# A change to a kernel

A Trainium2 kernel in raw Bass. Each change is traced through the code before it is run; then its result is given, and at the end why.

## The inputs

From the reference program:

~~~python
kernel_name = 'mk_decoder_preln_d1_seqx_r4_06ee3f'
~~~

The reference program's inputs, by name, type and shape:

~~~text
x: float32 [2, 1024, 256]
ctx_1024: float32 [2, 77, 256]
mask_BxS2_ik0: int32 [2, 77]
L0_attn_W_in: float32 [256, 4096]
L0_attn_b_in: float32 [4096]
L0_attn_W_out: float32 [1024, 256]
L0_attn_b_out: float32 [256]
L0_xattn_Wq: float32 [256, 256]
L0_xattn_bq: float32 [256]
L0_xattn_Wk: float32 [256, 256]
L0_xattn_bk: float32 [256]
L0_xattn_Wv: float32 [256, 256]
L0_xattn_bv: float32 [256]
L0_xattn_Wo: float32 [256, 256]
L0_xattn_bo: float32 [256]
L0_ffn_gate_w: float32 [8, 256]
L0_ffn_rms_w: float32 [256]
L0_ffn_W1: float32 [8, 704, 256]
L0_ffn_W2: float32 [8, 704, 256]
L0_ffn_W3: float32 [8, 256, 704]
~~~

## The kernel

This version passes the check below. Parts that the changes do not touch are left out, as marked.

~~~python
from contextlib import ExitStack
import concourse.bass as bass
from concourse import mybir
ALU = mybir.AluOpType
ACT = mybir.ActivationFunctionType
AX = mybir.AxisListType
F32 = mybir.dt.float32
F32R = mybir.dt.float32r
BF16 = mybir.dt.bfloat16
U32 = mybir.dt.uint32
P = 128
B, T, D = 2, 1024, 256
H, DH = 16, 64
DC = D // P
NT = B * T // P
SB = T // P
HALF = T // 2
# ... lines 18 to 28 left out
KC = 77
# ... lines 30 to 33 left out
XROWS = tuple(min(P, XK - P * j) for j in range(XCH))
HEAD0 = tuple(P * j // KC for j in range(XCH))
HEADS = tuple((P * j + XROWS[j] - 1) // KC - HEAD0[j] + 1 for j in range(XCH))
XSLOT = tuple(sum(HEADS[:j]) for j in range(XCH + 1))
LOGITS = ((0, 0, 0, 6), (1, 0, 6, 2), (1, 2, 8, 4), (2, 0, 12, 4))
LBANKS = ((0, 0, 6), (1, 6, 6), (2, 12, 4))
E, DE = 8, 704
NC = -(-DE // P)
DEL = DE - (NC - 1) * P
ET = NT + E
ES = 2 * ET
TT = 2 * P
W_PIECES = 3
NEG = -1e9
C_ID, C_SQ, C_ONES, C_SK, C_HM, C_IOTA, C_UNIT, C_VM, C_W = 0, 128, 256, 320, 322, 330, 338, 339, 339 + XSLOT[-1]
R_TRI, R_ONES, R_POS, R_TILE, R_STEP = 0, P, 2 * P, 3 * P, 3 * P + ES
R_EXCL = R_STEP + SB
# ... lines 51 to 57 stand in the diff
    for h in range(2):
        r = slice(h * DH, (h + 1) * DH)
        c[r, C_SK + h] = 1.0
    c[:, C_SQ:C_SQ + P] = 0.25
    c[:, C_ONES:C_ONES + DH] = 1.0
    c[np.arange(P), C_HM + np.arange(P) // XD] = 1.0
    c[:, C_IOTA:C_IOTA + E] = np.arange(E)
# ... lines 65 to 69 left out
def router_constants(np):
    c = np.zeros((P, R_W), np.float32)
    c[:, R_TRI:R_TRI + P] = np.triu(np.ones((P, P)), 1)
    c[:, R_ONES:R_ONES + P] = 1.0
    c[:, R_POS:R_POS + P] = np.arange(P)
    c[:, R_TILE:R_TILE + ES] = np.arange(ES)
    c[:, R_STEP:R_STEP + SB] = np.arange(SB) * TT
    c[:, R_STEP] = -1.0
    c[:, R_EXCL:R_EXCL + 9 * E] = np.tril(np.ones((9, E)), -1).reshape(-1)
# ... lines 79 to 85 stand in the diff
        def sb(name, shape, dt=F32):
            return ctx.enter_context(nc.sbuf_tensor(name, shape, dt))
        def psum(name, shape, dt=F32):
            return ctx.enter_context(nc.psum_tensor(name, shape, dt))
        def sem(name):
            return ctx.enter_context(nc.semaphore(name))
        ps_s = psum("ps_s", [P, 2, T])
# ... lines 93 to 100 stand in the diff
        stats = sb("stats", [P, NT, 6])
        mean_var = sb("mean_var", [P, NT, 2])
        std = sb("std", [P, NT])
# ... lines 104 to 123 left out
        wts = sb("wts", [P, 2, SB, T])
# ... lines 125 to 171 left out
        w_full = sb("w_full", [P, 2, NT, E])
# ... lines 173 to 176 left out
        def take(n):
            room_at[0] += n
            return room[:, room_at[0] - n:room_at[0]]
# ... lines 180 to 182 left out
        rc = take(R_W)
# ... lines 184 to 186 left out
        w3_sb = take(2 * W3).rearrange("p (s n d) -> p s n d", s=2, n=NC)
        y_in = qk[:, 0:2 * D].rearrange("p (s d) -> p s d", s=2)
# ... lines 189 to 195 left out
        w3_long = [x[:, W3_AT:W3_AT + (NC - 1) * D].rearrange("p (n d) -> p n d", d=D) for x in (x_hi_flat, x_lo_flat)]
        w3_short = [x[DEL:P, 0:D] for x in wqk_flat]
        h_four = [v[:].rearrange("p (n t) -> p n t", t=TT) for v in (k_hi, k_lo)]
        h_two = [v.rearrange("p (n t) -> p n t", t=TT) for v in wvg_flat]
        h_all = x_sb.rearrange("p n d -> p (n d)")[:, 0:NC * TT].rearrange("p (n t) -> p n t", t=TT)
        s_up = [rinv[:, 0:2 * TT], rinv[:, 2 * TT:4 * TT], qk_sq[:, 0:2 * TT]]
        def h_part(j, n):
# ... lines 203 to 209 stand in the diff
        over = take(E * SB).rearrange("p (e n) -> p e n", e=E)
        nt_e = take(E)
        ex_t = take(9 * E).rearrange("p (k e) -> p k e", e=E)
        starts = take(9)
        st128 = take(E)
# ... lines 215 to 221 stand in the diff
        flat = (v_aug[:].rearrange("p a b t -> p (a b t)"), vg[:].rearrange("p a t -> p (a t)"))
        oh_lo = [v[:, 0:NT * P // 2].bitcast(BF16).rearrange("p (n s) -> p n s", s=P) for v in flat]
        oh_hi = [v[:, 0:NT * ES].bitcast(BF16).rearrange("p (n j e) -> p n j e", j=2, e=ES) for v in (norms, qk)]
        flat_o, flat_h = (v[:].rearrange("p a t -> p (a t)") for v in (o_step, head_rows))
        OW = 3 * NT * ES // 2
        oh_w = [v.bitcast(BF16).rearrange("p (j n e) -> p j n e", j=3, e=ES) for v in (flat_o[:, 0:OW], flat_h[:, 2 * T - OW:])]
        w_parts = sb("w_parts", [P, 3, 2 * NT], BF16)
        w_rest = sb("w_rest", [P, 2, 2 * NT])
        w_slot = sb("w_slot", [P, ES])
        tok_put = sb("tok_put", [P, 2], U32)
        tab_i = sb("tab_i", [P, 2 * ET + 10], mybir.dt.int32)
        slot_i = sb("slot_i", [P, 2 * NT], U32)
        hl_i = sb("hl_i", [P, 4 * NT], U32)
        tok_i = sb("tok_i", [P, ES], U32)
        tok_now = sb("tok_now", [P, 2], U32)
        names = ("x_in", "xb_in", "cst_in", "c_in", "fill_s", "fill_ok", "xnb_ok", "max8_ok", "at_ok", "stats_ok", "aggr_ok", "std_ok", "rstd_ok", "xn_ok", "tr_ok", "xnt_ok",
# ... lines 238 to 242 left out
                 "ht_in", "ht_odd", "y_mm", "pt_mm", "xt_mm", "avx_mm", "q_mm", "ot_mm", "lg_mm", "out_mm", "yt_mm", "gl_mm",
                 "x1_ok", "st_ok", "mv_ok", "xn2_ok", "xnt2_ok", "ptd_ok", "den_ok", "o_ok", "qt_ok", "ot_ok", "l_ok",
                 "lmax_ok", "x2_ok", "st2_ok", "mv2_ok", "xin_ok", "y_ok", "yt_ok", "gl_ok", "yr_out",
# ... lines 246 to 253 stand in the diff
        C_IN, CTX_IN, CST_IN = 16 * (4 + 1 + 4 + 1 + 1), 16 * 3 * DC, 16 * (1 + 8)
        xn = [wts[:, 0, a:a + 2, :].rearrange("p a (b d) -> p (a b) d", d=D) for a in (0, 6)]
        TILES_AT = 2 * ET + E + 1
        block = ctx.enter_context(nc.Block())
        @block.sync
        def _(sp):
# ... lines 260 to 273 left out
            def store_pair(p):
                sp.wait_ge(S_.x_in, 16)
                sp.wait_ge(S_.h_ok, p + 1)
                sp.dma_start(h_t[bass.ds(p, 1)].rearrange("a p t -> p (a t)"), o_raw[:]).then_inc(S_.h_out, 16)
# ... lines 278 to 280 left out
                    src = b_in[k // 2, (k % 2) * DH:(k % 2 + 1) * DH]
                    sp.dma_start(b_all[h * DH:(h + 1) * DH, k], src).then_inc(S_.cst_in, 16)
# ... lines 283 to 290 stand in the diff
            sp.dma_start(b_qk_x[:], b_cols).then_inc(S_.c_in, 16)
            for k in range(4):
# ... lines 293 to 330 left out
            sp.dma_start(rc, r_consts).then_inc(S_.rc_in, 16)
# ... lines 332 to 335 left out
            def load_tile(src, par):
                sp.dma_start(h_tile[:, par], src).then_inc((S_.ht_in, S_.ht_odd)[par], 16)
            def store_rows(i):
                sp.wait_ge(S_.x_in, 16)
                sp.wait_ge(S_.y_ok, i + 1)
                sp.dma_start(y_rows[bass.ds(i * P, P)], y_n).then_inc(S_.yr_out, 16)
# ... lines 342 to 344 left out
                sp.dma_start(acc[bass.ds(i * P, P)], base_rows).then_inc(S_.ab_out, 16)
            def load_expert(e, slot):
                for k, w in enumerate((w1, w2)):
                    sp.dma_start(w12[:, slot, k], w[bass.ds(e, 1)].rearrange("e (c p) n -> p (e c) n", p=P)).then_inc(S_.e_in, 16)
                sp.dma_start(w3_sb[:, slot, 0:NC - 1], w3[bass.ds(e, 1), 0:(NC - 1) * P].rearrange(
                    "e (n p) d -> p (e n) d", p=P)).then_inc(S_.e_in, 16)
                sp.dma_start(w3_sb[DEL:P, slot, NC - 1], w3[bass.ds(e, 1), (NC - 1) * P:DE].rearrange(
                    "e p d -> p (e d)")).then_inc(S_.e_in, 16)
# ... lines 353 to 379 left out
            tiles = sp.value_load(tab_i[0:1, TILES_AT:TILES_AT + 1], min_val=NT - 3, max_val=ET - 3) + 3
# ... lines 381 to 386 left out
        def _(pe):
# ... lines 388 to 606 left out
            def logits(i, n, m0, m1):
# ... lines 608 to 613 left out
                for m, (bank, at, h, heads) in enumerate(LOGITS[m0:m1], m0):
                    c, h0 = h // HPC, h % HPC
                    rhs = k_blk[:, bass.ds(((i >> 3) & 1) * DC + c, 1), h0:h0 + heads, :].rearrange("p a h k -> p (a h k)")
                    at = (bank % 2) * HALF + at * KC
# ... lines 618 to 620 left out
            def turn_p(i, g, n):
# ... lines 622 to 628 left out
                for j in range(4 * g, min(4 * g + 4, XCH)):
                    at = (g % 2) * HALF + (j % 4) * P
# ... lines 631 to 721 left out
            rank = ps_s[:, 0, 0:(NT + 1) * E]
            a_flat = a17.rearrange("p n e -> p (n e)")
            pe.matmul(rank, sums[:, 0:P], a_flat, start=True, stop=True)
            for j in range(1, NT + 1):
# ... lines 726 to 733 stand in the diff
            def turn_in(k, n):
                for q in (S_.yg_even, S_.yg_odd):
                    pe.wait_ge(q, 16 * (k + 1))
                if n >= 1:
                    pe.wait_ge(S_.ytt_ok, 2 * k)
                for half in range(2):
                    for c in range(DC):
                        mm = pe.transpose(ps_o[:, c * TT + half * P:c * TT + (half + 1) * P], y_in[:, half, c * P:(c + 1) * P], ident)
                mm.then_inc(S_.yt2_mm, 1)
# ... lines 743 to 749 left out
            def up_gate(k, g, n):
                if g == 0:
                    pe.wait_ge(S_.ytt_ok, 2 * k + 2)
                pe.wait_ge(S_.wlo_ok, W_PIECES * k + g + 1)
                if n >= 1:
                    pe.wait_ge(S_.hm_ok, W_PIECES * (k - 1) + g + 1)
                if g < 2:
                    for j in range(2):
                        for kind in range(2):
                            out = ps_s[:, g, kind * HALF + j * TT:kind * HALF + (j + 1) * TT]
                            mm = hidden(k, out, [lambda c, w=w: w[g][:, kind, c, j * P:(j + 1) * P] for w in w_wide])
                else:
                    for kind in range(2):
                        hidden(k, ps_p[:, kind * HALF:kind * HALF + TT], [lambda c, w=w: w[:, kind, c] for w in w_fifth])
                    mm = hidden(k, ps_p[:, TT:2 * TT], [lambda c, w=w: w[:, c].rearrange("p k n -> p (k n)") for w in w_both])
                mm.then_inc(S_.ug_mm, 1)
            def down(k, n):
# ... lines 767 to 773 stand in the diff
                    for at, j in enumerate(order):
                        r = slice(DEL, P) if j == NC - 1 else slice(0, P)
                        h_hi, h_lo = (h_part(v, j)[r, half * P:(half + 1) * P] for v in range(2))
                        w_hi, w_lo = (w3_short if j == NC - 1 else [w[:, j] for w in w3_long])
# ... lines 778 to 801 stand in the diff
            tiles = pe.value_load(tab_i[0:1, TILES_AT:TILES_AT + 1], min_val=NT - 3, max_val=ET - 3) + 3
            turn_in(0, 0)
            expert_tile(0, 0)
            expert_tile(1, 1)
# ... lines 806 to 812 stand in the diff
            dve.memset(eps_d[:], EPS_D)
            dve.memset(eps_ln[:], EPS_LN)
# ... lines 815 to 853 left out
            def copy_q(n):
# ... lines 855 to 857 left out
                dve.tensor_scalar(q32[:], ps_p[:], bias(0, n), -2.0, ALU.add, ALU.mult).then_inc(S_.q_ok, 1)
            def copy_k(n):
# ... lines 860 to 863 left out
                dve.tensor_scalar(k32[:], src, bias(1, n), None, ALU.add).then_inc(S_.k_cp, 1)
# ... lines 865 to 877 left out
            def copy_k2(n):
                dve.wait_ge(S_.k2_mm, n + 1)
                dve.tensor_copy(k2[:], ps_o[:, 0:NB] if isinstance(n, int) and n == 0 else ps_s[:, 0, 0:NB]).then_inc(S_.k2_ok, 1)
            def copy_vt(n):
                dve.wait_ge(S_.v_proj, n + 1)
                dve.tensor_scalar(v_t[:], ps_p[:], bias(2, n), None, ALU.add).then_inc(S_.vt_ok, 1)
# ... lines 884 to 934 left out
            def context():
# ... lines 936 to 958 left out
                for b in range(B):
                    for j in range(XCH):
                        rows, at = XROWS[j], slice(XSLOT[j], XSLOT[j + 1])
# ... lines 962 to 1061 left out
            def mask_max(i, n):
                m = mask_f[:, bass.ds((i >> 3) & 1, 1), :]
                def mask(r):
# ... lines 1065 to 1068 left out
                    at = (bank % 2) * HALF
# ... lines 1070 to 1189 left out
            dve.tensor_tensor(a17[:, 0:NT], w_full[:, 0], w_full[:, 1], ALU.add).then_inc(S_.a_ok, 1)
            dve.wait_ge(S_.pe_ok, 1)
            dve.tensor_scalar(pw[:, 2], pw[:, 1], 1.0, None, ALU.add).then_inc(S_.pw_ok, 1)
# ... lines 1193 to 1195 left out
            dve.tensor_tensor(pw[:, 4], pw[:, 3], pw[:, 1], ALU.mult).then_inc(S_.pw_ok, 1)
            dve.wait_ge(S_.rc_in, 16)
            dve.wait_ge(S_.rank_mm, 1)
            dve.tensor_tensor(over, ps_s[:, 0, NT * E:(NT + 1) * E].unsqueeze(2).broadcast_to([P, E, SB]),
                              rc[:, R_STEP:R_STEP + SB].unsqueeze(1).broadcast_to([P, E, SB]), ALU.is_gt).then_inc(S_.rt_ok, 1)
            dve.wait_ge(S_.rt_ok, 1)
            dve.tensor_reduce(nt_e, over, AX.X, ALU.add).then_inc(S_.rt_ok, 1)
            dve.wait_ge(S_.rt_ok, 2)
            dve.tensor_tensor(ex_t, nt_e.unsqueeze(1).broadcast_to([P, 9, E]),
                              rc[:, R_EXCL:R_EXCL + 9 * E].rearrange("p (k e) -> p k e", e=E), ALU.mult).then_inc(S_.rt_ok, 1)
            dve.wait_ge(S_.rt_ok, 3)
# ... lines 1207 to 1233 stand in the diff
            dve.tensor_scalar(hl_i[:, 2 * NT:], slot_i[:], P - 1, None, ALU.bitwise_and).then_inc(S_.hl_ok, 1)
            dve.wait_ge(S_.hl_ok, 1)
# ... lines 1236 to 1261 stand in the diff
            dve.wait_ge(S_.wp_ok, 1)
            dve.tensor_tensor(w_rest[:, 0], w_all, w_parts[:, 0], ALU.subtract).then_inc(S_.wp_ok, 1)
            dve.wait_ge(S_.wp_ok, 2)
# ... lines 1265 to 1270 stand in the diff
                dve.tensor_tensor(one_hot, rc[:, R_TILE:R_TILE + ES].unsqueeze(1).broadcast_to([P, NT, ES]),
                                  hl_f[:, k * NT:(k + 1) * NT].unsqueeze(2).broadcast_to([P, NT, ES]),
                                  ALU.is_equal).then_inc(S_.wp_ok, 1)
                dve.wait_ge(S_.wp_ok, 5 + 2 * k)
                for j in (1, 2):
                    q = dve.tensor_tensor(oh_w[k][:, j], one_hot,
                                          w_parts[:, j, k * NT:(k + 1) * NT].unsqueeze(2).broadcast_to([P, NT, ES]), ALU.mult)
                q.then_inc(S_.wp_ok, 1)
                dve.wait_ge(S_.wp_ok, 6 + 2 * k)
# ... lines 1280 to 1286 stand in the diff
                    dve.wait_ge(S_.wslot_ok, j)
                    dve.tensor_tensor(w_slot[:], w_slot[:], part[:, j], ALU.add).then_inc(S_.wslot_ok, 1)
            def raw_parts(slot, g):
                raw12 = w12[:, bass.ds(slot, 1)].rearrange("p s k c n -> p (s k) c n")
                if g < 2:
                    return ((raw12[:, :, :, g * TT:(g + 1) * TT], [w[g] for w in w_wide]),)
                return ((raw12[:, :, :, 4 * P:5 * P], w_fifth), (raw12[:, :, :, 5 * P:], [w.rearrange("p c k n -> p k c n") for w in w_both]))
            def low_parts(k, slot, g):
                dve.wait_ge(S_.whi_ok, W_PIECES * k + g + 1)
                for raw12, (hi, lo) in raw_parts(slot, g):
                    low = dve.tensor_tensor(lo, raw12, hi.bitcast(F32), ALU.subtract)
                low.then_inc(S_.wlo_ok, 1)
            def low_down(k, slot):
                dve.wait_ge(S_.w3h_ok, k + 1)
                raw3 = w3_sb[:, bass.ds(slot, 1)].rearrange("p s n d -> p (s n) d")
                dve.tensor_tensor(w3_long[1], raw3[:, 0:NC - 1], w3_long[0].bitcast(F32), ALU.subtract)
                dve.tensor_tensor(w3_short[1], raw3[DEL:P, NC - 1], w3_short[0].bitcast(F32), ALU.subtract).then_inc(S_.w3l_ok, 1)
            def slot_of(k):
                return dve.value_load(tab_i[0:1, bass.ds(ET + k, 1)], min_val=0, max_val=1)
            def copy_in(k):
                dve.wait_ge(S_.yt2_mm, k + 1)
                hi, lo = (y[:, bass.ds(k & 1, 1)].rearrange("p a c t -> p (a c t)") for y in (y_hi, y_lo))
                dve.tensor_copy(hi, ps_o[:, 0:HALF]).then_inc(S_.ytt_ok, 1)
                dve.wait_ge(S_.ytt_ok, 2 * k + 1)
                dve.tensor_tensor(lo, ps_o[:, 0:HALF], hi.bitcast(F32), ALU.subtract).then_inc(S_.ytt_ok, 1)
            def gated(k, g, n):
                dve.wait_ge(S_.silu_ok, W_PIECES * k + g + 1)
                if n >= 1:
                    dve.wait_ge(S_.hlo_ok, 2 * (k - 1) + (2 if g == 2 else 1))
                if g < 2:
                    dve.tensor_tensor(h_all[:, 2 * g:2 * g + 2].rearrange("p n t -> p (n t)"), s_up[g], ps_s[:, g, HALF:],
                                      ALU.mult).then_inc(S_.hm_ok, 1)
                else:
                    dve.tensor_tensor(h_all[:, 4], s_up[2][:, 0:TT], ps_p[:, HALF:HALF + TT], ALU.mult)
                    dve.tensor_tensor(h_all[DEL:P, 5], s_up[2][DEL:P, TT:], ps_p[DEL:P, TT:2 * TT], ALU.mult).then_inc(S_.hm_ok, 1)
            def low_hidden(k, part):
                dve.wait_ge(S_.hh_ok, 2 * k + part + 1)
# ... lines 1324 to 1332 stand in the diff
                    low_parts(k + 1, slot_next, 0)
                if n == 1:
                    read_slot_weights()
                gated(k, 1, n)
                if not last:
# ... lines 1338 to 1353 stand in the diff
            weigh_slots(0)
            expert_tile(0, 0)
            expert_tile(1, 1)
            tiles = dve.value_load(tab_i[0:1, TILES_AT:TILES_AT + 1], min_val=NT - 3, max_val=ET - 3) + 3
            with dve.Fori(2, tiles - 1) as k:
# ... lines 1359 to 1361 left out
        def _(act):
# ... lines 1363 to 1367 left out
            def turned_high(k):
# ... lines 1369 to 1371 left out
                act.activation(xn_hi[:, c, n * HALF:(n + 1) * HALF], src, ACT.Copy).then_inc(S_.xh_ok, 1)
# ... lines 1373 to 1380 left out
            act.activation(k_hi[:], k_step[:], ACT.Copy).then_inc(S_.hi_ok, 1)
            def chunk(start, end):
                return wts[:, :, start:end, :].rearrange("p h b t -> p h (b t)")
            def rows_log(n):
# ... lines 1385 to 1387 left out
                act.activation(rinv[:], ps_p[:], ACT.Ln, bias=eps_d[:, 0:1]).then_inc(S_.rln_ok, 1)
            def rows_inverse(n):
                act.wait_ge(S_.rln_ok, n + 1)
                act.activation(rinv[:], rinv[:], ACT.Exp, scale=-1.0).then_inc(S_.r_ok, 1)
# ... lines 1392 to 1398 left out
            def weights(n, first):
                act.preload_act_table_set("natural_log_exp_and_others")
                for c, (start, end) in enumerate(LOGS):
# ... lines 1402 to 1404 left out
                    act.activation(chunk(start, end), chunk(start, end), ACT.Exp, scale=-2.0).then_inc(S_.w_ok, 1)
# ... lines 1406 to 1416 left out
            def probs_t(i, g, n):
# ... lines 1418 to 1421 left out
                act.activation(p_t[:, j0:j1, :].rearrange("p j t -> p (j t)"), ps_p[:, 0:(j1 - j0) * P],
                               ACT.Copy).then_inc(S_.pta_ok, 1)
            def rstd_of(i, src, dst, scale, eps, logged, ready):
                act.activation(dst, src, ACT.Ln, bias=eps[:, 0:1], scale=scale).then_inc(logged, 1)
                act.wait_ge(logged, i + 1)
                act.activation(dst, dst, ACT.Exp, scale=-0.5).then_inc(ready, 1)
# ... lines 1428 to 1462 left out
            def silu(k, g, n):
                act.wait_ge(S_.ug_mm, W_PIECES * k + g + 1)
                if n >= 1:
                    act.wait_ge(S_.hm_ok, W_PIECES * (k - 1) + g + 1)
                if g < 2:
                    act.activation(s_up[g], ps_s[:, g, 0:HALF], ACT.Silu).then_inc(S_.silu_ok, 1)
                else:
                    act.activation(s_up[2][:, 0:TT], ps_p[:, 0:TT], ACT.Silu)
                    act.activation(s_up[2][DEL:P, TT:], ps_p[0:DEL, TT:2 * TT], ACT.Silu).then_inc(S_.silu_ok, 1)
            def high_parts(k, slot, g, n):
                if n >= 1:
                    act.wait_ge(S_.ug_mm, W_PIECES * (k - 1) + g + 1)
                raw12 = w12[:, bass.ds(slot, 1)].rearrange("p s k c n -> p (s k) c n")
                if g < 2:
                    high = act.activation(w_wide[0][g], raw12[:, :, :, g * TT:(g + 1) * TT], ACT.Copy)
                else:
                    act.activation(w_fifth[0], raw12[:, :, :, 4 * P:5 * P], ACT.Copy)
                    high = act.activation(w_both[0].rearrange("p c k n -> p k c n"), raw12[:, :, :, 5 * P:], ACT.Copy)
                high.then_inc(S_.whi_ok, 1)
            def high_down(k, slot, n):
                if n >= 1:
                    act.wait_ge(S_.w3_mm, k)
                raw3 = w3_sb[:, bass.ds(slot, 1)].rearrange("p s n d -> p (s n) d")
                act.activation(w3_long[0], raw3[:, 0:NC - 1], ACT.Copy)
                act.activation(w3_short[0], raw3[DEL:P, NC - 1], ACT.Copy).then_inc(S_.w3h_ok, 1)
            def high_hidden(k, part, n):
                act.wait_ge(S_.hm_ok, W_PIECES * k + (3 if part else 2))
# ... lines 1490 to 1511 stand in the diff
                    high_parts(k + 1, slot_next, 0, 1)
                silu(k, 1, n)
                if not last:
# ... lines 1515 to 1538 stand in the diff
            def split_w(n, raw, hi, lo, landed, done, projected, width):
                pool.wait_ge(landed, 16 * DC * (n + 1))
                if not (isinstance(n, int) and n == 0):
# ... lines 1542 to 1547 left out
                w.then_inc(done, 1)
                pool.wait_ge(done, 2 * n + 1)
                for c in range(DC):
                    w = pool.tensor_tensor(out_lo[:, c], src[:, c], out_hi[:, c].bitcast(F32), ALU.subtract)
                w.then_inc(done, 1)
# ... lines 1553 to 1556 left out
            def square_q(n, turned):
# ... lines 1558 to 1560 left out
                pool.tensor_tensor(q_sq(n)[:], q32[:], q32[:], ALU.mult).then_inc(S_.sqq_ok, 1)
            def square_k(n):
# ... lines 1563 to 1565 left out
                pool.tensor_tensor(k_sq[:], k32[:], k32[:], ALU.mult).then_inc(S_.sqk_ok, 1)
            def add_block(n, b):
# ... lines 1568 to 1573 left out
                pool.tensor_tensor(acc_w[:, 0], acc_w[:, 0], wts[:, 0, b], ALU.add).then_inc(S_.add_ok, 1)
            def gate_rows(n):
# ... lines 1576 to 1578 left out
                pool.tensor_tensor(g, g, rinv[:], ALU.mult).then_inc(S_.gr_ok, 1)
# ... lines 1580 to 1614 left out
            def step(t, s1=True, s2=True, s4=True):
                if s4:
# ... lines 1617 to 1619 left out
                    pool.tensor_tensor(x2, x2s, xin, ALU.add).then_inc(S_.base_ok, 1)
                if s2:
                    for r, (_, h, heads) in enumerate(LBANKS):
                        pool.wait_ge(S_.lmax_ok, 3 * t + r - 2)
                        pool.tensor_tensor(lg[:, h:h + heads, :], lg[:, h:h + heads, :],
                                           lmax[:, h:h + heads].unsqueeze(2).broadcast_to([P, heads, KC]), ALU.subtract).then_inc(S_.sub_ok, 1)
                if s1:
                    x1 = x_sb[:, bass.ds(t, 1), :].rearrange("p a d -> p (a d)")
                    pool.wait_ge(S_.xn2_ok, t + 1)
                    pool.tensor_tensor(x1, x1s, brow[:, 2], ALU.add).then_inc(S_.x1b_ok, 1)
            for t in range(4):
                step(t, s2=t >= 1, s4=t >= 3)
            with pool.Fori(4, NT) as t:
# ... lines 1633 to 1690 stand in the diff
    import numpy as np
    import concourse.bacc as bacc
    from concourse.bass_utils import run_bass_kernel_spmd
    a = np.asarray
# ... lines 1695 to 1718 left out
~~~

## The check

Each version is built for the chip and then run in the instruction-level simulator with its race detector on. The run must end, and the outputs must be finite and agree with the reference within bounds. A version can fail by a data race, a semaphore race, a deadlock, NaN or inf, wrong values, a read of memory that it has not written, or a refusal by the build. The simulator fills memory that was never written with NaN and refuses most reads of bytes that still belong to an earlier tile.

## Change 1, to the kernel above

~~~diff
--- before.py
+++ after.py
@@ -51,7 +51,7 @@
 R_SIGN, R_TOK = R_EXCL + 9 * E, R_EXCL + 10 * E
 R_LANE = R_TOK + NT
 R_PAD = R_LANE + 1
-R_W = R_PAD + 1
+R_W = R_PAD + ES
 def constants(np):
     c = np.zeros((P, C_W), np.float32)
     c[:, C_ID:C_ID + P] = np.eye(P)
@@ -79,7 +79,7 @@
     c[:, R_SIGN:R_SIGN + E - 1] = [(-1) ** k for k in range(E - 1)]
     c[:, R_TOK:R_TOK + NT] = np.arange(NT)
     c[:, R_LANE] = np.arange(P) + 1
-    c[:, R_PAD] = np.arange(P) + NT * P + 1
+    c[:, R_PAD:R_PAD + ES] = NT * P + 1 + np.arange(P)[:, None] + P * (np.arange(ES) % 2)
     return c
 def program(nc, x, ctx_t, mask, w_in, b_in, w_out, w_x, b_cols, rows_in, gate_w, w1, w2, w3, consts, r_consts, out):
     with ExitStack() as ctx:
@@ -93,8 +93,8 @@
         ps_o = psum("ps_o", [P, T])
         ps_p = psum("ps_p", [P, T])
         h_t = nc.dram_tensor("h_t", [PAIRS, P, T], F32, kind="Internal").ap()
-        y_rows = nc.dram_tensor("y_rows", [NT * P + P, D], F32, kind="Internal").ap()
-        acc = nc.dram_tensor("acc", [NT * P + P, D], F32, kind="Internal").ap()
+        y_rows = nc.dram_tensor("y_rows", [NT * P + 2 * P, D], F32, kind="Internal").ap()
+        acc = nc.dram_tensor("acc", [NT * P + 2 * P, D], F32, kind="Internal").ap()
         cst = sb("cst", [P, C_W])
         xn_hi = sb("xn_hi", [P, DC, B * T], F32R)
         xn_lo = sb("xn_lo", [P, DC, B * T], F32R)
@@ -203,7 +203,7 @@
             return h_four[j][:, n] if n < 4 else h_two[j][:, n - 4]
         o_sb = norms[:, 0:2 * D].rearrange("p (s d) -> p s d", s=2)
         x_first = [wts[:, 1, a:a + 2, :].rearrange("p a (b d) -> p (a b) d", d=D) for a in (0, 6)]
-        zeros = wts[:, 1, 4, 0:D]
+        zeros = wts[:, 1, 4, 0:2 * D]
         room_at[0] = tile_at
         a17 = take((NT + 1) * E // 2).bitcast(BF16).rearrange("p (n e) -> p n e", e=E)
         sums = take(P).bitcast(BF16)
@@ -215,7 +215,7 @@
         past = take(ET * (E - 1)).rearrange("p (i e) -> p i e", e=E - 1)
         tab_f = take(2 * ES)
         base = take(NT * E).rearrange("p (n e) -> p n e", e=E)
-        pick = take(NT * E).rearrange("p (n e) -> p n e", e=E)
+        pick = take(2 * NT * E).rearrange("p (n e) -> p n e", e=E)
         slot_f = take(2 * NT)
         hl_f = take(4 * NT)
         assert room_at[0] <= tile_at + H // 2 * D
@@ -246,8 +246,8 @@
                  "pta_ok", "lr1", "r1_ok", "lr2", "r2_ok", "ms_ok", "lr3", "r3_ok", "exp_ok",
                  "x1b_ok", "sub_ok", "base_ok", "top_ok", "ctx_in", "topf_ok", "dlt_ok", "pe_ok", "pw_ok", "wlo_ok",
                  "rc_in", "oh_ok", "a_ok", "rank_mm", "rt_ok", "tab_ok", "slot_ok", "hl_ok", "oh2_ok", "tok_mm", "tok_ok",
-                 "e_in", "now_first", "now_even", "now_odd", "yg_even", "yg_odd", "yt2_mm", "ytt_ok", "ug_mm", "silu_ok", "hm_ok", "hh_ok", "hlo_ok",
-                 "w3h_ok", "w3l_ok", "w3_mm", "o_ok2", "os_even", "os_odd", "put_first", "put_even", "put_odd", "zero_ok", "zero_out", "ab_out", "wp_ok", "ohw_ok", "wslot_mm", "wslot_ok", "done")
+                 "e_in", "now_first", "now_next", "yg_even", "yg_odd", "yt2_mm", "ytt_ok", "ug_mm", "silu_ok", "hm_ok", "hh_ok", "hlo_ok",
+                 "w3h_ok", "w3l_ok", "w3_mm", "o_ok2", "os_even", "os_odd", "put_ok", "zero_ok", "zero_out", "ab_out", "wp_ok", "ohw_ok", "wslot_mm", "wslot_ok", "done")
         s = {n: sem(n) for n in names}
         S_ = type("Sems", (), s)
         ident = cst[:, C_ID:C_ID + P]
@@ -283,8 +283,8 @@
             sp.dma_start(x_first[1], x[1].rearrange("(n p) d -> p n d", p=P)).then_inc(S_.xb_in, 16)
             load_vg(0, 0)
             sp.wait_ge(S_.zero_ok, 1)
-            sp.dma_start(y_rows[NT * P:], zeros).then_inc(S_.zero_out, 16)
-            sp.dma_start(acc[NT * P:], zeros).then_inc(S_.zero_out, 16)
+            sp.dma_start(y_rows[NT * P:].rearrange("(p r) d -> p (r d)", r=2), zeros).then_inc(S_.zero_out, 16)
+            sp.dma_start(acc[NT * P:].rearrange("(p r) d -> p (r d)", r=2), zeros).then_inc(S_.zero_out, 16)
             load_qk(1, 1)
             for k in range(4):
                 sp.dma_start(w_x_sb[:, k], w_x[k].rearrange("(c p) n -> p c n", p=P)).then_inc(S_.c_in, 16)
@@ -726,8 +726,9 @@
                 mm = pe.matmul(rank[:, j * E:], sums[:, P:2 * P], a_flat[:, 0:(NT + 1 - j) * E], start=False,
                                stop=True, skip_group_check=True)
             mm.then_inc(S_.rank_mm, 1)
-            pe.wait_ge(S_.oh2_ok, 1)
             for r in range(2 * NT):
+                if r % NT == 0:
+                    pe.wait_ge(S_.oh2_ok, r // NT + 1)
                 mm = pe.matmul(ps_s[:, 0, 512:512 + 2 * ES], oh_lo[r // NT][:, r % NT],
                                oh_hi[r // NT][:, r % NT].rearrange("p j e -> p (j e)"), start=r == 0, stop=r == 2 * NT - 1)
             mm.then_inc(S_.tok_mm, 1)
@@ -767,7 +768,7 @@
                 pe.wait_ge(S_.hlo_ok, 2 * k + 2)
                 pe.wait_ge(S_.w3l_ok, k + 1)
                 if n >= 1:
-                    pe.wait_ge(S_.o_ok2, 2 * k)
+                    pe.wait_ge(S_.o_ok2, k)
                 for half in range(2):
                     out = ps_o[:, HALF + half * D:HALF + (half + 1) * D]
                     order = [*range(NC)] if half == 0 else [NC - 1, *range(NC - 1)]
@@ -778,24 +779,37 @@
                         for m, (h, w) in enumerate(((h_hi, w_hi), (h_hi, w_lo), (h_lo, w_hi))):
                             mm = pe.matmul(out, h, w, start=at == m == 0, stop=m == 2 and at == NC - 1)
                 mm.then_inc(S_.w3_mm, 1)
+            def down_last(k):
+                banks = ps_o[:, 0:D], ps_o[:, HALF:HALF + D]
+                pe.wait_ge(S_.o_ok2, k)
+                for part, chunks in enumerate((range(0, 4), range(4, NC))):
+                    pe.wait_ge(S_.hm_ok, W_PIECES * k + 2 + part)
+                    for half in range(2):
+                        for j in chunks:
+                            r = slice(DEL, P) if j == NC - 1 else slice(0, P)
+                            mm = pe.matmul(banks[half], h_all[r, j, half * P:(half + 1) * P], w3_sb[r, (E - 1) % 2, j],
+                                           start=j == 0, stop=j == NC - 1)
+                        if part:
+                            mm.then_inc(S_.w3_mm, 1)
             def slot_weights():
+                pe.wait_ge(S_.hm_ok, W_PIECES)
                 for k in range(2):
                     pe.wait_ge(S_.ohw_ok, k + 1)
                     for n in range(NT):
-                        mm = pe.matmul(ps_o[:, HALF:HALF + 3 * ES], oh_lo[k][:, n], oh_w[k][:, :, n],
+                        mm = pe.matmul(ps_p[:, HALF + TT:HALF + TT + 3 * ES], oh_lo[k][:, n], oh_w[k][:, :, n],
                                        start=k == n == 0, stop=k == 1 and n == NT - 1)
                 mm.then_inc(S_.wslot_mm, 1)
             def expert_tile(k, n, last=False):
                 up_gate(k, 0, n)
                 if not last:
                     turn_in(k + 1, n + 1)
+                up_gate(k, 1, n)
                 if n == 1:
                     slot_weights()
-                up_gate(k, 1, n)
                 if n >= 1:
-                    if n == 1:
-                        pe.wait_ge(S_.wslot_ok, 3)
                     down(k - 1, n - 1)
+                if n == 1:
+                    pe.wait_ge(S_.wslot_ok, 3)
                 up_gate(k, 2, n)
             pe.wait_ge(S_.tab_ok, 1)
             pe.wait_ge(S_.gl_ok, NT)
@@ -806,7 +820,7 @@
             with pe.Fori(2, tiles - 1) as k:
                 expert_tile(k, 2)
             expert_tile(tiles - 1, 2, last=True)
-            down(tiles - 1, 2)
+            down_last(tiles - 1)
         @block.vector
         def _(dve):
             dve.memset(zeros, 0.0).then_inc(S_.zero_ok, 1)
@@ -1207,27 +1221,15 @@
             dve.tensor_reduce(starts, ex_t, AX.X, ALU.add).then_inc(S_.rt_ok, 1)
             dve.wait_ge(S_.rt_ok, 4)
             dve.tensor_scalar(st128, starts[:, 0:E], float(TT), None, ALU.mult).then_inc(S_.rt_ok, 1)
-            dve.tensor_tensor(past, rc[:, R_TILE:R_TILE + ET].unsqueeze(2).broadcast_to([P, ET, E - 1]),
-                              starts[:, 1:E].unsqueeze(1).broadcast_to([P, ET, E - 1]), ALU.is_ge).then_inc(S_.rt_ok, 1)
             dve.wait_ge(S_.rt_ok, 5)
             dve.tensor_tensor(base, ps_s[:, 0, 0:NT * E].rearrange("p (n e) -> p n e", e=E),
                               st128.unsqueeze(1).broadcast_to([P, NT, E]), ALU.add).then_inc(S_.rt_ok, 1)
+            dve.wait_ge(S_.rt_ok, 6)
+            dve.tensor_tensor(pick.rearrange("p (k n) e -> p k (n e)", k=2), w_full[:].rearrange("p k n e -> p k (n e)"),
+                              base.rearrange("p n e -> p (n e)").unsqueeze(1).broadcast_to([P, 2, NT * E]), ALU.mult).then_inc(S_.rt_ok, 1)
             dve.wait_ge(S_.rt_ok, 7)
-            dve.tensor_reduce(tab_f[:, 0:ET], past, AX.X, ALU.add).then_inc(S_.rt_ok, 1)
-            dve.tensor_tensor(pick, w_full[:, 0], base, ALU.mult).then_inc(S_.rt_ok, 1)
-            dve.wait_ge(S_.rt_ok, 9)
-            dve.tensor_scalar(tab_f[:, 0:ET], tab_f[:, 0:ET], 1.0, 64.0, ALU.add, ALU.mult)
-            dve.tensor_tensor(past, past, rc[:, R_SIGN:R_SIGN + E - 1].unsqueeze(1).broadcast_to([P, ET, E - 1]), ALU.mult)
-            dve.tensor_reduce(slot_f[:, 0:NT], pick, AX.X, ALU.add).then_inc(S_.rt_ok, 1)
-            dve.wait_ge(S_.rt_ok, 10)
-            dve.tensor_reduce(tab_f[:, ET:2 * ET], past, AX.X, ALU.add)
-            dve.tensor_copy(tab_f[:, 2 * ET:2 * ET + 9], starts)
-            dve.tensor_scalar(tab_f[:, TILES_AT:TILES_AT + 1], starts[:, E:E + 1], -3.0, None, ALU.add)
-            dve.tensor_tensor(pick, w_full[:, 1], base, ALU.mult).then_inc(S_.rt_ok, 1)
-            dve.wait_ge(S_.rt_ok, 11)
-            dve.tensor_reduce(slot_f[:, NT:], pick, AX.X, ALU.add).then_inc(S_.rt_ok, 1)
-            dve.tensor_copy(tab_i[:], tab_f[:, 0:2 * ET + 10]).then_inc(S_.tab_ok, 1)
-            dve.wait_ge(S_.rt_ok, 12)
+            dve.tensor_reduce(slot_f, pick, AX.X, ALU.add).then_inc(S_.rt_ok, 1)
+            dve.wait_ge(S_.rt_ok, 8)
             dve.tensor_copy(slot_i[:], slot_f).then_inc(S_.slot_ok, 1)
             dve.wait_ge(S_.slot_ok, 1)
             dve.tensor_scalar(hl_i[:, 0:2 * NT], slot_i[:], P.bit_length() - 1, None, ALU.logical_shift_right)
@@ -1236,26 +1238,14 @@
             dve.tensor_copy(hl_f, hl_i[:]).then_inc(S_.hl_ok, 1)
             dve.wait_ge(S_.hl_ok, 2)
             for k in range(2):
-                q = dve.tensor_tensor(oh_hi[k][:, :, 0], rc[:, R_TILE:R_TILE + ES].unsqueeze(1).broadcast_to([P, NT, ES]),
-                                      hl_f[:, k * NT:(k + 1) * NT].unsqueeze(2).broadcast_to([P, NT, ES]), ALU.is_equal)
-            q.then_inc(S_.hl_ok, 1)
-            for k in range(2):
+                dve.tensor_tensor(oh_hi[k][:, :, 0], rc[:, R_TILE:R_TILE + ES].unsqueeze(1).broadcast_to([P, NT, ES]),
+                                  hl_f[:, k * NT:(k + 1) * NT].unsqueeze(2).broadcast_to([P, NT, ES]), ALU.is_equal).then_inc(S_.hl_ok, 1)
                 dve.tensor_tensor(oh_lo[k], rc[:, R_POS:R_POS + P].unsqueeze(1).broadcast_to([P, NT, P]),
                                   hl_f[:, (2 + k) * NT:(3 + k) * NT].unsqueeze(2).broadcast_to([P, NT, P]), ALU.is_equal)
-            dve.wait_ge(S_.hl_ok, 3)
-            for k in range(2):
+                dve.wait_ge(S_.hl_ok, 3 + k)
                 dve.tensor_tensor(oh_hi[k][:, :, 1], oh_hi[k][:, :, 0],
                                   rc[:, R_TOK:R_TOK + NT].unsqueeze(2).broadcast_to([P, NT, ES]), ALU.mult)
-                q = dve.tensor_scalar(oh_hi[k][:, :, 0], oh_hi[k][:, :, 0], rc[:, R_LANE:R_LANE + 1], None, ALU.mult)
-            q.then_inc(S_.oh2_ok, 1)
-            dve.wait_ge(S_.tok_mm, 1)
-            dve.tensor_scalar(tab_f[:, 0:ES], ps_s[:, 0, 512 + ES:512 + 2 * ES], float(P), -1.0, ALU.mult, ALU.add)
-            dve.tensor_scalar(tab_f[:, ES:2 * ES], ps_s[:, 0, 512:512 + ES], 0.0, rc[:, R_PAD:R_PAD + 1],
-                              ALU.is_equal, ALU.mult).then_inc(S_.tok_ok, 1)
-            dve.wait_ge(S_.tok_ok, 1)
-            dve.tensor_tensor(tab_f[:, 0:ES], tab_f[:, 0:ES], tab_f[:, ES:2 * ES], ALU.add).then_inc(S_.tok_ok, 1)
-            dve.wait_ge(S_.tok_ok, 2)
-            dve.tensor_tensor(tok_i[:], tab_f[:, 0:ES], ps_s[:, 0, 512:512 + ES], ALU.add).then_inc(S_.tok_ok, 1)
+                dve.tensor_scalar(oh_hi[k][:, :, 0], oh_hi[k][:, :, 0], rc[:, R_LANE:R_LANE + 1], None, ALU.mult).then_inc(S_.oh2_ok, 1)
             w_all = pw[:, 3:5].rearrange("p k n -> p (k n)")
             dve.wait_ge(S_.pw_ok, 3)
             dve.tensor_copy(w_parts[:, 0], w_all).then_inc(S_.wp_ok, 1)
@@ -1265,6 +1255,28 @@
             dve.tensor_copy(w_parts[:, 1], w_rest[:, 0]).then_inc(S_.wp_ok, 1)
             dve.wait_ge(S_.wp_ok, 3)
             dve.tensor_tensor(w_parts[:, 2], w_rest[:, 0], w_parts[:, 1], ALU.subtract).then_inc(S_.wp_ok, 1)
+            dve.wait_ge(S_.tok_mm, 1)
+            dve.tensor_scalar(tab_f[:, 0:ES], ps_s[:, 0, 512 + ES:512 + 2 * ES], float(P), -1.0, ALU.mult, ALU.add)
+            dve.scalar_tensor_tensor(out=tab_f[:, ES:2 * ES], in0=ps_s[:, 0, 512:512 + ES], scalar=0.0, in1=rc[:, R_PAD:R_PAD + ES],
+                                     op0=ALU.is_equal, op1=ALU.mult).then_inc(S_.tok_ok, 1)
+            dve.wait_ge(S_.tok_ok, 1)
+            dve.tensor_tensor(tab_f[:, 0:ES], tab_f[:, 0:ES], tab_f[:, ES:2 * ES], ALU.add).then_inc(S_.tok_ok, 1)
+            dve.wait_ge(S_.tok_ok, 2)
+            dve.tensor_tensor(tok_i[:], tab_f[:, 0:ES], ps_s[:, 0, 512:512 + ES], ALU.add).then_inc(S_.tok_ok, 1)
+            dve.tensor_tensor(past, rc[:, R_TILE:R_TILE + ET].unsqueeze(2).broadcast_to([P, ET, E - 1]),
+                              starts[:, 1:E].unsqueeze(1).broadcast_to([P, ET, E - 1]), ALU.is_ge).then_inc(S_.rt_ok, 1)
+            dve.wait_ge(S_.tok_ok, 3)
+            dve.wait_ge(S_.rt_ok, 9)
+            dve.tensor_reduce(tab_f[:, 0:ET], past, AX.X, ALU.add).then_inc(S_.rt_ok, 1)
+            dve.wait_ge(S_.rt_ok, 10)
+            dve.tensor_scalar(tab_f[:, 0:ET], tab_f[:, 0:ET], 1.0, 64.0, ALU.add, ALU.mult)
+            dve.tensor_tensor(past, past, rc[:, R_SIGN:R_SIGN + E - 1].unsqueeze(1).broadcast_to([P, ET, E - 1]), ALU.mult).then_inc(S_.rt_ok, 1)
+            dve.tensor_copy(tab_f[:, 2 * ET:2 * ET + 9], starts)
+            dve.tensor_scalar(tab_f[:, TILES_AT:TILES_AT + 1], starts[:, E:E + 1], -3.0, None, ALU.add)
+            dve.wait_ge(S_.rt_ok, 11)
+            dve.tensor_reduce(tab_f[:, ET:2 * ET], past, AX.X, ALU.add).then_inc(S_.rt_ok, 1)
+            dve.wait_ge(S_.rt_ok, 12)
+            dve.tensor_copy(tab_i[:], tab_f[:, 0:2 * ET + 10]).then_inc(S_.tab_ok, 1)
             def weigh_slots(k):
                 dve.wait_ge(S_.hl_ok, 2)
                 one_hot = oh_w[k][:, 0]
@@ -1280,7 +1292,7 @@
                 dve.tensor_tensor(one_hot, one_hot, w_parts[:, 0, k * NT:(k + 1) * NT].unsqueeze(2).broadcast_to([P, NT, ES]),
                                   ALU.mult).then_inc(S_.ohw_ok, 1)
             def read_slot_weights():
-                part = ps_o[:, HALF:HALF + 3 * ES].rearrange("p (j e) -> p j e", j=3)
+                part = ps_p[:, HALF + TT:HALF + TT + 3 * ES].rearrange("p (j e) -> p j e", j=3)
                 dve.wait_ge(S_.wslot_mm, 1)
                 dve.tensor_copy(w_slot[:], part[:, 0]).then_inc(S_.wslot_ok, 1)
                 for j in (1, 2):
@@ -1324,9 +1336,8 @@
                 hi, lo = (h_four, h_two)[part]
                 dve.tensor_tensor(lo, h_all[:, 4 * part:min(4 * part + 4, NC)], hi.bitcast(F32), ALU.subtract).then_inc(S_.hlo_ok, 1)
             def expert_tile(k, n, last=False):
-                slot = slot_of(k)
                 if not last:
-                    slot_next = slot_of(k + 1)
+                    slot, slot_next = slot_of(k), slot_of(k + 1)
                 gated(k, 0, n)
                 if not last:
                     copy_in(k + 1)
@@ -1338,16 +1349,16 @@
                     low_parts(k + 1, slot_next, 1)
                 if n == 0:
                     weigh_slots(1)
-                low_hidden(k, 0)
+                if not last:
+                    low_hidden(k, 0)
                 gated(k, 2, n)
-                low_down(k, slot)
-                low_hidden(k, 1)
                 if not last:
+                    low_down(k, slot)
+                    low_hidden(k, 1)
                     low_parts(k + 1, slot_next, 2)
+            for g in range(W_PIECES):
+                low_parts(0, 0, g)
             dve.wait_ge(S_.tab_ok, 1)
-            slot = slot_of(0)
-            for g in range(W_PIECES):
-                low_parts(0, slot, g)
             dve.wait_ge(S_.ab_out, 16 * NT)
             dve.memset(h_all[0:DEL, 5], 0.0)
             copy_in(0)
@@ -1490,22 +1501,25 @@
                 if n >= 1:
                     act.wait_ge(S_.w3_mm, k)
                 act.activation((h_four, h_two)[part][0], h_all[:, 4 * part:min(4 * part + 4, NC)], ACT.Copy).then_inc(S_.hh_ok, 1)
-            def copy_out(k, n):
+            def copy_out(k, n, last=False):
                 act.wait_ge(S_.w3_mm, k + 1)
                 act.wait_ge(S_.wslot_ok, 3)
                 for half in range(2):
+                    at = half * HALF if last else HALF + half * D
+                    if last and half:
+                        act.wait_ge(S_.w3_mm, k + 2)
                     if n >= 1:
                         act.wait_ge((S_.os_even, S_.os_odd)[half], 16 * k)
-                    act.activation(o_sb[:, half], ps_o[:, HALF + half * D:HALF + (half + 1) * D], ACT.Copy,
-                                   scale=w_slot[:, bass.ds(2 * k + half, 1)]).then_inc(S_.o_ok2, 1)
+                    o = act.activation(o_sb[:, half], ps_o[:, at:at + D], ACT.Copy,
+                                   scale=w_slot[:, bass.ds(2 * k + half, 1)])
+                o.then_inc(S_.o_ok2, 1)
             def slot_of(k):
                 return act.value_load(tab_i[0:1, bass.ds(ET + k, 1)], min_val=0, max_val=1)
             def count_of(k):
                 return act.value_load(tab_i[0:1, bass.ds(k, 1)], min_val=64, max_val=64 * E)
             def expert_tile(k, n, last=False):
-                slot = slot_of(k)
                 if not last:
-                    slot_next, count = slot_of(k + 1), count_of(k + 1)
+                    slot, slot_next, count = slot_of(k), slot_of(k + 1), count_of(k + 1)
                 silu(k, 0, n)
                 if not last:
                     act.wait_ge(S_.e_in, count)
@@ -1515,24 +1529,24 @@
                     high_parts(k + 1, slot_next, 1, 1)
                 if n >= 1:
                     copy_out(k - 1, n - 1)
-                high_hidden(k, 0, n)
+                if not last:
+                    high_hidden(k, 0, n)
                 silu(k, 2, n)
-                high_down(k, slot, n)
-                high_hidden(k, 1, n)
                 if not last:
+                    high_down(k, slot, n)
+                    high_hidden(k, 1, n)
                     high_parts(k + 1, slot_next, 2, 1)
-            act.wait_ge(S_.tab_ok, 1)
-            slot = slot_of(0)
             act.wait_ge(S_.e_in, 64)
             for g in range(W_PIECES):
-                high_parts(0, slot, g, 0)
+                high_parts(0, 0, g, 0)
+            act.wait_ge(S_.tab_ok, 1)
             expert_tile(0, 0)
             expert_tile(1, 1)
             tiles = act.value_load(tab_i[0:1, TILES_AT:TILES_AT + 1], min_val=NT - 3, max_val=ET - 3) + 3
             with act.Fori(2, tiles - 1) as k:
                 expert_tile(k, 2)
             expert_tile(tiles - 1, 2, last=True)
-            copy_out(tiles - 1, 2)
+            copy_out(tiles - 1, 2, last=True)
         @block.gpsimd
         def _(pool):
             unit = cst[:, C_UNIT:C_UNIT + 1].broadcast_to([P, T])
@@ -1633,58 +1647,45 @@
                 step(t)
             for t in range(NT, NT + 3):
                 step(t, s1=False, s2=t <= NT)
-            def fetch(k, par, n):
-                i = 2 * k + par
-                q = (S_.yg_even, S_.yg_odd)[par]
-                now = (S_.now_even, S_.now_odd)[par] if n else S_.now_first
+            def fetch_tile(k, now, nth):
                 pool.wait_ge(S_.tok_ok, 3)
-                if n >= 1:
-                    pool.wait_ge(q, 16 * k)
+                if not (isinstance(k, int) and k == 0):
+                    for q in (S_.yg_even, S_.yg_odd):
+                        pool.wait_ge(q, 16 * k)
                     pool.wait_ge(S_.yt2_mm, k)
-                pool.tensor_copy(tok_now[:, par:par + 1], tok_i[:, bass.ds(i, 1)]).then_inc(now, 1)
+                pool.tensor_copy(tok_now[:], tok_i[:, bass.ds(2 * k, 2)]).then_inc(now, 1)
                 pool.wait_ge(S_.slot_ok, 1)
-                pool.wait_ge(now, k if n else par + 1)
-                pool.indirect_dma_start(out=y_in[:, par], out_offset=None, in_=y_rows,
-                                        in_offset=bass.IndirectOffsetOnAxis(ap=tok_now[:, par:par + 1], axis=0)).then_inc(q, 16)
-            def put(k, par, first=False):
-                i = 2 * k + par
-                now = S_.put_first if first else (S_.put_even, S_.put_odd)[par]
-                pool.wait_ge(S_.o_ok2, i + 1)
-                if par:
-                    pool.wait_ge(S_.os_even, 16 * (k + 1))
-                if not first:
-                    pool.wait_ge(S_.os_odd, 16 * k)
-                    if not par:
-                        pool.wait_ge(S_.os_even, 16 * k)
-                pool.tensor_copy(tok_put[:, par:par + 1], tok_i[:, bass.ds(i, 1)]).then_inc(now, 1)
+                pool.wait_ge(now, nth)
+                for half, q in enumerate((S_.yg_even, S_.yg_odd)):
+                    pool.indirect_dma_start(out=y_in[:, half], out_offset=None, in_=y_rows,
+                                            in_offset=bass.IndirectOffsetOnAxis(ap=tok_now[:, half:half + 1], axis=0)).then_inc(q, 16)
+            def put_tile(nth):
+                if not (isinstance(nth, int) and nth == 1):
+                    for q in (S_.os_even, S_.os_odd):
+                        pool.wait_ge(q, 16 * (nth - 1))
+                pool.tensor_copy(tok_put[:], tok_i[:, bass.ds(2 * nth - 2, 2)]).then_inc(S_.put_ok, 1)
                 pool.wait_ge(S_.slot_ok, 1)
-                pool.wait_ge(now, par + 1 if first else k)
-                pool.indirect_dma_start(out=acc, out_offset=bass.IndirectOffsetOnAxis(ap=tok_put[:, par:par + 1], axis=0),
-                                        in_=o_sb[:, par], in_offset=None,
-                                        compute_op=ALU.add).then_inc((S_.os_even, S_.os_odd)[par], 16)
+                pool.wait_ge(S_.put_ok, nth)
+                pool.wait_ge(S_.o_ok2, nth)
+                for half, q in enumerate((S_.os_even, S_.os_odd)):
+                    pool.indirect_dma_start(out=acc, out_offset=bass.IndirectOffsetOnAxis(ap=tok_put[:, half:half + 1], axis=0),
+                                            in_=o_sb[:, half], in_offset=None, compute_op=ALU.add).then_inc(q, 16)
             pool.wait_ge(S_.zero_out, 32)
             pool.wait_ge(S_.yr_out, 16 * NT)
-            fetch(0, 0, 0)
-            fetch(0, 1, 0)
+            fetch_tile(0, S_.now_first, 1)
             pool.wait_ge(S_.tab_ok, 1)
             tiles = pool.value_load(tab_i[0:1, TILES_AT:TILES_AT + 1], min_val=NT - 3, max_val=ET - 3) + 3
             pool.wait_ge(S_.ab_out, 16 * NT)
-            def fetch_tile(k):
-                for half in range(2):
-                    fetch(k, half, 1)
-            def put_tile(k, first=False):
-                for half in range(2):
-                    put(k, half, first)
-            fetch_tile(1)
-            fetch_tile(2)
-            fetch_tile(3)
-            put_tile(0, True)
-            with pool.Fori(4, tiles) as k:
-                fetch_tile(k)
-                put_tile(k - 3)
-            put_tile(tiles - 3)
+            fetch_tile(1, S_.now_first, 2)
+            fetch_tile(2, S_.now_first, 3)
+            fetch_tile(3, S_.now_next, 1)
+            put_tile(1)
+            with pool.Fori(2, tiles - 2) as nth:
+                fetch_tile(nth + 2, S_.now_next, nth)
+                put_tile(nth)
             put_tile(tiles - 2)
             put_tile(tiles - 1)
+            put_tile(tiles)
 def kernel(x, ctx_1024, mask_BxS2_ik0, L0_attn_W_in, L0_attn_b_in, L0_attn_W_out, L0_attn_b_out,
            L0_xattn_Wq, L0_xattn_bq, L0_xattn_Wk, L0_xattn_bk, L0_xattn_Wv, L0_xattn_bv, L0_xattn_Wo, L0_xattn_bo,
            L0_ffn_gate_w, L0_ffn_rms_w, L0_ffn_W1, L0_ffn_W2, L0_ffn_W3):
~~~

### Trace

1. The hunks in order. Constants: `R_W = R_PAD + ES`, and the pad table becomes 48 columns, value 2049 + p + 128·(j%2). DRAM: `y_rows` and `acc` gain 128 rows; `zeros` becomes 512 wide. Scratch: `pick` doubles. Semaphores: `now_even/odd` and the `put_*` trio go; `now_next` and `put_ok` come. SP: the two zero stores. PE: split `oh2_ok` wait, `o_ok2` threshold, new `down_last`, slot weights moved to `ps_p`. DVE: routing reordered, last-tile splits dropped. ACT: one `o_ok2` per tile, first weight split moved before `tab_ok`. Pool: fetch and put per whole tile.

2. Scratch after `tile_at`: 68+128+64+8+72+9+8+168+96+128+256+32+64 = 1101 columns, against the assert's 2048. `rc` grows by 47 columns in `room`, whose size is left out, so that total cannot be formed.

3. Pad rows. For an empty slot `tok_i` = 0·128 − 1 + 2049 + p + 128·(j%2) + 0, at most 2303, and the tensors have 2304 rows. The stores view 256 rows as 128 × 512, the shape of `zeros`, and `dve.memset(zeros, 0.0)` writes that whole view before `zero_ok`. Pool still waits `zero_out` 32. `x_first` covers blocks 0, 1, 6 and 7, so block 4 does not meet it.

4. Operand legality of the new `scalar_tensor_tensor`: in0 is PSUM, in1 is `rc` in SBUF. The Trainium skill allows a VectorE instruction one tensor input from PSUM, and this has one. `rc_in` was waited on earlier on the same queue.

5. DVE counts. `rt_ok`: over 1, nt_e 2, ex_t 3, starts 4, st128 5, base 6, pick 7, slot_f 8, past 9, reduce 10, signed past 11, second reduce 12. Each reader waits on its producer: 5 before base, 6 before pick, 7 before the reduce, 8 before `slot_i`, 9, 10, 11 and 12 before `tab_i`. The tab writes reuse `tab_f` only after `wait_ge(S_.tok_ok, 3)`, when `tok_i` has read it. `tab_f[:, 0:58]` is fully written: 0:24, 24:48, 48:57, 57.

6. One-hot handoff. For k=0 `hl_ok` reaches 3, for k=1 it reaches 4, with waits 3+k. `oh2_ok` is 1 after set 0 and 2 after set 1; PE waits 1 at r=0 and 2 at r=16. The increment sits on the last write of each set on the DVE queue. Could the new order of tok before tab form a cycle? PE runs rank, then tok, then waits `tab_ok`; tok needs only `oh2_ok`. No cycle.

7. Slot weights at `ps_p` columns 768 to 912 share the second bank with gate output 512:768 of piece 2. `pe.wait_ge(S_.hm_ok, W_PIECES)` means `gated(0, 2)` has read tile 0's data. Its start flag clears bits of the bank, but no group is open there. DVE reads it, and `wait_ge(S_.wslot_ok, 3)` stands before `up_gate(1, 2)`. Meanwhile `down(0)` writes `ps_o`, another bank. Does DVE block? In tile 1 it waits `wslot_mm` before `gated(1,1)`; PE needs for `up_gate(1,1)` only `wlo_ok` 5 and `hm_ok` 2, both from tile 0, and `ohw_ok` 2 also from tile 0. It proceeds.

8. `o_ok2` now rises by one per tile, on the second half's activation. ScalarE is strict FIFO and the increment is engine-attached, the same form as the two-part `silu`. `down(k)` waits k, meaning copies 0..k−1 are out. Pool's `put_tile(nth)` waits nth. All consistent.

9. The last tile. Every expert has at least one tile because `c[:, R_STEP] = -1.0` makes the first comparison always true, so the last tile belongs to expert 7, slot 1, which is `(E - 1) % 2`. PE reads raw `w3_sb` with no `e_in` wait of its own. ACT waited `count` = 512 in the tile before, then raised `whi_ok`; DVE followed with `wlo_ok`; `up_gate` waited on it. All four loads are ordered before the read.

10. `down_last` banks: `ps_o[:, 0:256]` was read by `copy_in(tiles-1)`, closed by `ytt_ok` 2k+2 in `up_gate(k,0)`. `ps_o[:, 512:768]` held tile tiles−2, closed by `o_ok2` k. The two groups interleave in different banks, so neither start harms the other. `hm_ok` 3k+2 covers chunks 0 to 3, 3k+3 covers 4 and 5. `w3_mm` becomes k+1 then k+2, and `copy_out` waits each before its half; ACT reads one bank while PE writes the other. Chunk 5 uses partitions 64:128 in both operands, both fp32.

11. Dropped `hh_ok`, `hlo_ok`, `w3h_ok`, `w3l_ok` for the last tile: in print only `down`, `gated` and next-tile code use them, none after the last tile. SP's expert reload waits are left out; a reload into a slot needs only experts 0 to 5 finished, at least two tiles earlier.

12. Pool by hand. Fetch 0, 1, 2 raise `now_first` 1, 2, 3; fetch 3 raises `now_next` 1; loop nth=2 fetches tile 4 with count 2; the last trip nth=tiles−3 fetches tiles−1. Puts 1, 2..tiles−3, then tiles−2, tiles−1, tiles: all tiles once. Fetch nth+2 needs `yt2_mm` nth+2, from `turn_in(nth+1)` inside tile nth, whose rows came a trip earlier. Put nth needs the copy of tile nth−1, also in tile nth. `copy_out(nth-1)` needs put nth−1, already issued. No deadlock at 16 tiles or more.

13. The two accumulating scatters of a tile are now unordered. The skill's DMA page warns that overlapping accumulates lose additions. Do rows overlap? Both halves serve one expert, so real tokens differ; pads are 2048+p against 2176+p, and lanes differ within a half. Disjoint. Successive tiles wait both `os_*` semaphores.

14. ACT's `high_parts(0, 0, g, 0)` now runs before `tab_ok`, guarded by `e_in` 64 and its own history. Tile 0 is slot 0, so the data is right. The targets `w_wide`, `w_fifth` and `w_both` are declared in left-out lines; `w3_long` in the x_hi/x_lo flats at `W3_AT` suggests those two buffers, whose aliases' last readers are not printed. No conflict can be derived from print.

15. Weighing: counts, banks and bounds agree, and no fault follows from the printed lines. The riskiest new access is the pair of concurrent scatter-adds, closed by the `P * (np.arange(ES) % 2)` pad split. The residual doubt is the early ACT write and the shift in `room`. The forecast is a pass.

Verdict before the run: it passes the check (chance of passing: 79 in 100).

### Result

The version passed the check. It also gave the right result on a Trainium2 chip.

## Why change 1 passed

A near version failed with a data race:

~~~text
RaceCondition: Single-core race (core 0)
READ(acc) without proper synchronization with prior op WRITE(acc) that updates os_even to 64, but this READ only waited on os_even >= 48. Both are SDMA packets (numbered per (queue, engine) ring, over the whole run, in the order their producers registered them): prior is packet #20 on SWDGE queue 0 (qPoolDynamic) engine 7; current is packet #21 on SWDGE queue 0 (qPoolDynamic) engine 7: same ring (engine 7), but no packet from #20 up to (not including) #21 carries DMB, and a bit on the later packet itself orders nothing before it. Remedy: DMB on the earlier packet (or one between them) if the p [cut]
[cut]
~~~

From that version to this one (the hunks that bear on the fault; 2 others are left out):

~~~diff
--- before.py
+++ after.py
@@ -52,5 +52,5 @@
 R_LANE = R_TOK + NT
 R_PAD = R_LANE + 1
-R_W = R_PAD + 1
+R_W = R_PAD + ES
 def constants(np):
     c = np.zeros((P, C_W), np.float32)
@@ -80,5 +80,5 @@
     c[:, R_TOK:R_TOK + NT] = np.arange(NT)
     c[:, R_LANE] = np.arange(P) + 1
-    c[:, R_PAD] = np.arange(P) + NT * P + 1
+    c[:, R_PAD:R_PAD + ES] = NT * P + 1 + np.arange(P)[:, None] + P * (np.arange(ES) % 2)
     return c
 def program(nc, x, ctx_t, mask, w_in, b_in, w_out, w_x, b_cols, rows_in, gate_w, w1, w2, w3, consts, r_consts, out):
@@ -94,6 +94,6 @@
         ps_p = psum("ps_p", [P, T])
         h_t = nc.dram_tensor("h_t", [PAIRS, P, T], F32, kind="Internal").ap()
-        y_rows = nc.dram_tensor("y_rows", [NT * P + P, D], F32, kind="Internal").ap()
-        acc = nc.dram_tensor("acc", [NT * P + P, D], F32, kind="Internal").ap()
+        y_rows = nc.dram_tensor("y_rows", [NT * P + 2 * P, D], F32, kind="Internal").ap()
+        acc = nc.dram_tensor("acc", [NT * P + 2 * P, D], F32, kind="Internal").ap()
         cst = sb("cst", [P, C_W])
         xn_hi = sb("xn_hi", [P, DC, B * T], F32R)
@@ -1258,6 +1258,6 @@
             dve.wait_ge(S_.tok_mm, 1)
             dve.tensor_scalar(tab_f[:, 0:ES], ps_s[:, 0, 512 + ES:512 + 2 * ES], float(P), -1.0, ALU.mult, ALU.add)
-            dve.tensor_scalar(tab_f[:, ES:2 * ES], ps_s[:, 0, 512:512 + ES], 0.0, rc[:, R_PAD:R_PAD + 1],
-                              ALU.is_equal, ALU.mult).then_inc(S_.tok_ok, 1)
+            dve.scalar_tensor_tensor(out=tab_f[:, ES:2 * ES], in0=ps_s[:, 0, 512:512 + ES], scalar=0.0, in1=rc[:, R_PAD:R_PAD + ES],
+                                     op0=ALU.is_equal, op1=ALU.mult).then_inc(S_.tok_ok, 1)
             dve.wait_ge(S_.tok_ok, 1)
             dve.tensor_tensor(tab_f[:, 0:ES], tab_f[:, 0:ES], tab_f[:, ES:2 * ES], ALU.add).then_inc(S_.tok_ok, 1)
~~~

The fragile place is the pair of scatter-adds in `put_tile`. Both are issued after the same waits, `16 * (nth - 1)` on each of `os_even` and `os_odd`, so nothing orders half 1's read-modify-write of `acc` after half 0's write. They are safe only if no row is named by both.

Real tokens of the two halves differ. Empty slots take their row from the pad table, and `c[:, R_PAD:R_PAD + ES] = NT * P + 1 + np.arange(P)[:, None] + P * (np.arange(ES) % 2)` gives 2048 + p to even slots and 2176 + p to odd ones. The larger `acc` and the table-wide operand in `scalar_tensor_tensor` carry that split.

The near version had one pad column, so a lane empty in both halves named row 2048 + p twice. Its message fits: a READ of `acc` that waited only `os_even` >= 48 met a WRITE that raises `os_even` to 64. That is the fourth tile's half 0, with its half 1 as the likely reader, on one SWDGE ring. The DMA page of the Trainium skill gives the rule: an accumulate beside another access of the same bytes must wait for the earlier DMA's semaphore, and sharing one ring does not order the earlier write before the later read.

The trace in hindsight. The forecast was right. Step 13 decided it: it recounted the pads as 2048+p against 2176+p and found the halves disjoint, and step 3 bounded the row at 2303 of 2304. Recounted, the scratch sum of 1101 columns, the `rt_ok` chain to 12 and the `tab_f` range 0:58 hold. Step 11 is wrong on one point: `hh_ok` and `w3h_ok` are waited on by `low_hidden` and `low_down` of the same tile, which it does not name. Its conclusion stands, because the change also drops both calls for the last tile. The pass settles the doubts that steps 2 and 14 left open in the tested run: the shift in `room` and the early ACT write before `tab_ok`. Steps 2, 11 and 14 rested partly on left-out lines, step 11 for the expert reload waits. The chip run gave the right result too.

To carry over. When a change lets two accumulating scatters run without a wait between them, check that their index sets are disjoint, padding rows for empty slots included, and that the destination is sized and zeroed for the added rows.
